# A change to a kernel

A Trainium2 kernel in Tile. Each change is traced through the code before it is run; then its result is given, and at the end why.

## The inputs

The reference program's inputs, by name, type and shape:

~~~text
L0_attn_x: float32 [4, 512, 128]
L0_attn_in_proj_w: float32 [512, 128]
L0_attn_in_proj_b: float32 [512]
L0_attn_conv_w: float32 [256, 1, 4]
L0_attn_conv_b: float32 [256]
L0_attn_dt_w: float32 [256, 256]
L0_attn_dt_b: float32 [256]
L0_attn_A_log: float32 [256, 16]
L0_attn_B_w: float32 [16, 256]
L0_attn_B_b: float32 [16]
L0_attn_C_w: float32 [16, 256]
L0_attn_C_b: float32 [16]
L0_attn_D: float32 [256]
L0_attn_out_w: float32 [128, 256]
L0_attn_out_b: float32 [128]
L0_ffn_gate_w: float32 [128, 8]
L0_ffn_gate_b: float32 [8]
L0_ffn_w1: float32 [8, 128, 512]
L0_ffn_b1: float32 [8, 512]
L0_ffn_w2: float32 [8, 512, 128]
L0_ffn_b2: float32 [8, 128]
L1_attn_w_qkv: float32 [128, 384]
L1_attn_w_proj: float32 [128, 128]
L1_attn_b_proj: float32 [128]
L1_attn_ln_gamma: float32 [128]
L1_attn_ln_beta: float32 [128]
L1_ffn_gate_w: float32 [8, 128]
L1_ffn_w1: float32 [8, 128, 704]
L1_ffn_w2: float32 [8, 704, 128]
L1_ffn_w3: float32 [8, 128, 704]
L2_attn_w_in: float32 [384, 128]
L2_attn_w_out: float32 [128, 128]
L2_attn_ln_gamma: float32 [128]
L2_attn_ln_beta: float32 [128]
L2_ffn_gate_w: float32 [128, 8]
L2_ffn_w1: float32 [8, 128, 64]
L2_ffn_b1: float32 [8, 64]
L2_ffn_w2: float32 [8, 64, 128]
L2_ffn_b2: float32 [8, 128]
L3_attn_qkv_w: float32 [384, 128]
L3_attn_qkv_b: float32 [384]
L3_attn_out_w: float32 [128, 128]
L3_attn_out_b: float32 [128]
L3_ffn_Wg: float32 [128, 16]
L3_ffn_W1: float32 [16, 128, 256]
L3_ffn_b1: float32 [16, 256]
L3_ffn_W2: float32 [16, 256, 128]
L3_ffn_b2: float32 [16, 128]
~~~

## The kernel

This version passes the check below. Parts that the changes do not touch are left out, as marked.

~~~python
import math
from contextlib import ExitStack, contextmanager
from types import SimpleNamespace
import concourse.bass as bass
import concourse.tile as tile
import ml_dtypes
import numpy as np
from concourse import mybir
from concourse._compat import with_exitstack
F32 = mybir.dt.float32
BF16 = mybir.dt.bfloat16
I32 = mybir.dt.int32
# ... lines 13 to 16 left out
DRAM = bass.MemoryType.DRAM
P = 128
B, L, D = 4, 512, 128
N = B * L
NC = N // P
EPS = 1e-5
NEG = -1e10
H, HD = 16, 8
# ... lines 25 to 27 left out
PARTS, FAR, SHIFT = 6, 6 * HD, 60
INNER, STATE, KCONV = 256, 16, 4
E0, FF0 = 8, 512
NF0 = FF0 // P
E1, FF1 = 4, 704
NF1 = (FF1 + P - 1) // P
SLOT = 256
TILES0, TILES1 = ((2 * N - e) // SLOT + e for e in (E0, E1))
E2, FF2 = 8, 64
E3, FF3 = 16, 256
CAP3 = math.ceil(1.25 * N / E3)
SLOTS = E3 * CAP3
NSC = SLOTS // P
_COLS = {}
_at = 0
for _name, _n in (
    ("in_b", 4), ("conv_w", 2 * KCONV), ("conv_b", 2), ("dt_b", 2), ("A_log", 2 * STATE), ("D", 2),
    ("B_b", 1), ("C_b", 1), ("b1_2", E2 // 2), ("b1_3", E3 * 2), ("b2_3", E3), ("q_b", 1), ("k_b", 1),
):
    _COLS[_name] = (_at, _n)
    _at += _n
NCOLS = _at
_ROWS = {n: i for i, n in enumerate(("out_b0", "b_proj1", "gamma1", "beta1", "gamma2", "beta2", "v_b3", "out_b3", "gate_b0"))}
_CST = {}
# ... lines 52 to 58 stand in the diff
NCST = _at
_RT = {}
_at = 0
for _name, _n in (("before", P), ("ones", P), ("tile", TILES0), ("full", N // SLOT), ("carry", E0 * NC), ("part", 1)):
    _RT[_name] = (_at, _n)
    _at += _n
NRT = _at
def _constants():
    f = np.float32
    c = np.zeros((P, NCST), f)
    def put(name, v):
        at, n = _CST[name]
        c[:, at : at + n] = v
    i = np.arange(P)
    put("ident", np.eye(P))
    rot = np.zeros((P, P))
    for d in range(0, P, 2):
        rot[d + 1, d] = -1.0
        rot[d, d + 1] = 1.0
    put("rot", rot)
    put("tri", i[None, :] < i[:, None])
    for name, e in (("tri8", 8), ("tri4", 4)):
# ... lines 81 to 87 stand in the diff
        ("full", SLOT * np.arange(N // SLOT)), ("carry", np.tile(np.arange(NC) > 0, E0)),
        ("part", i[:, None]),
    ):
        at, n = _RT[name]
        route[:, at : at + n] = v
    th = np.repeat(f(1000.0) ** (f(-2.0) * np.arange(1, HD // 2 + 1, dtype=f) / f(HD)), 2).astype(f)
    args = np.arange(1, L + 1, dtype=f)[:, None] * th[None, :]
    rope = np.stack([np.tile(fn(args.astype(np.float64)).T, (H, 1)) for fn in (np.cos, np.sin)], axis=1).astype(f)
    kb = np.zeros((P, L), f)
    qb = np.zeros((P, NG, 2, L), f)
    pos = np.arange(L)
# ... lines 99 to 108 left out
                for m in range(2):
                    slope = 0.5 ** (4 * g + 2 * m + j)
                    qb[r, g, m] = sign * slope * (pos // P - b) * P
                    qb[r + 1, g, m] = sign * slope * (pos % P)
                    qb[r + 2, g, m] = -sign * slope
    dist = -np.abs(i[:, None] - i[None, :])
    diag = dist[:, None, :] * (0.5 ** np.arange(H))[None, :, None]
    mask = np.where(i[None, :] <= i[:, None], 0.0, NEG)
    b = np.concatenate([np.eye(P)[:, None], mask[:, None], diag], axis=1).astype(ml_dtypes.bfloat16)
    sel2 = np.zeros((PARTS, E2, E2, FF2), f)
    sel2[:3] = np.eye(E2)[None, :, :, None]
# ... lines 120 to 125 stand in the diff
    out = {"x": a["L0_attn_x"].reshape(N, D)}
    def t(x):
        return np.ascontiguousarray(x)
    def chunked(x, n):
        return t(x.reshape(n, P, -1).transpose(1, 0, 2))
    cols = np.zeros((P, NCOLS), f)
    def put(name, v):
        at, n = _COLS[name]
        cols[: v.shape[0], at : at + n] = v.reshape(v.shape[0], n)
    put("in_b", chunked(a["L0_attn_in_proj_b"], 4))
    put("conv_w", chunked(a["L0_attn_conv_w"].reshape(INNER, KCONV), 2))
    put("conv_b", chunked(a["L0_attn_conv_b"], 2))
    put("dt_b", chunked(a["L0_attn_dt_b"], 2))
    alog = a["L0_attn_A_log"].reshape(2, 4, 4, 8, STATE)
    put("A_log", t(alog.transpose(4, 3, 0, 2, 1)).reshape(P, 2 * STATE))
    put("D", chunked(a["L0_attn_D"], 2))
    for name in ("B_b", "C_b"):
        put(name, np.repeat(a[f"L0_attn_{name}"], 8)[:, None])
    put("b1_2", chunked(a["L2_ffn_b1"].reshape(-1), E2 // 2))
    put("b1_3", chunked(a["L3_ffn_b1"].reshape(-1), E3 * 2))
    put("b2_3", a["L3_ffn_b2"].T)
    qkv3 = a["L3_attn_qkv_w"].reshape(H, 3, HD, D)
    b3 = a["L3_attn_qkv_b"].reshape(H, 3, HD)
    for name, k in (("q_b", 0), ("k_b", 1)):
        put(name, b3[:, k].reshape(P, 1))
    out["cols"] = cols
    rows = np.zeros((len(_ROWS), D), f)
    for name, v in (
        ("out_b0", a["L0_attn_out_b"]), ("b_proj1", a["L1_attn_b_proj"]), ("gamma1", a["L1_attn_ln_gamma"]),
        ("beta1", a["L1_attn_ln_beta"]), ("gamma2", a["L2_attn_ln_gamma"]), ("beta2", a["L2_attn_ln_beta"]),
        ("v_b3", b3[:, 2].reshape(-1)), ("out_b3", a["L3_attn_out_b"]), ("gate_b0", a["L0_ffn_gate_b"]),
    ):
        rows[_ROWS[name], : v.size] = v
    out["rows"] = rows.reshape(1, -1)
    gates = [a["L0_ffn_gate_w"], a["L1_ffn_gate_w"][:E1].T, a["L2_ffn_gate_w"], a["L3_ffn_Wg"]]
    out["gates"] = t(np.concatenate(gates, axis=1))
    out["m_in"] = t(a["L0_attn_in_proj_w"].T)
    out["m_dt"] = chunked(a["L0_attn_dt_w"].T, 2)
    bc = np.concatenate([np.repeat(a["L0_attn_B_w"], 8, axis=0), np.repeat(a["L0_attn_C_w"], 8, axis=0)])
    out["m_bc"] = chunked(bc.T, 2)
    out["m_out"] = chunked(a["L0_attn_out_w"].T, 2)
    def attn(i, q, k, v, o):
        out[f"a{i}_qk"] = t(np.stack([q.reshape(D, D).T, k.reshape(D, D).T], axis=1))
        out[f"a{i}_vo"] = t(np.stack([v, o], axis=1))
    w = a["L1_attn_w_qkv"].T.reshape(3, H, HD, D)
    attn(1, w[0], w[1], w[2].reshape(D, D).T, a["L1_attn_w_proj"])
    w = a["L2_attn_w_in"].reshape(3, H, HD, D)
    attn(2, w[0], w[1], w[2].reshape(D, D).T, a["L2_attn_w_out"].T)
    attn(3, qkv3[:, 0], qkv3[:, 1], qkv3[:, 2].reshape(D, D).T, a["L3_attn_out_w"].T)
    w2 = a["L0_ffn_w2"].reshape(E0, NF0, P, D).transpose(0, 2, 1, 3).reshape(E0, P, NF0 * D)
    b1 = a["L0_ffn_b1"].reshape(E0, NF0, P).transpose(0, 2, 1)
    out["f0_w"] = t(np.concatenate([a["L0_ffn_w1"], w2, b1], axis=2).reshape(E0 * P, -1))
    for i, w1, w2 in ((1, "w1", "w2"), (2, "w1", "w2"), (3, "W1", "W2")):
        out[f"f{i}_w1"], out[f"f{i}_w2"] = a[f"L{i}_ffn_{w1}"], a[f"L{i}_ffn_{w2}"]
    pad = NF1 * P - FF1
    w1, w3 = (np.pad(out.pop("f1_w1") if n == "w1" else a["L1_ffn_w3"], ((0, 0), (0, 0), (0, pad))) for n in ("w1", "w3"))
    w2 = np.pad(out.pop("f1_w2"), ((0, 0), (0, pad), (0, 0))).reshape(-1, NF1, P, D).transpose(0, 2, 1, 3)
    w13 = np.stack([w.reshape(-1, D, NF1, P) for w in (w1, w3)], axis=3)
    out["f1_w"] = t(np.concatenate([w13.reshape(-1, D, 2 * NF1 * P), w2.reshape(-1, P, NF1 * D)], axis=2).reshape(-1, 3 * NF1 * P))
    out["f0_b2"], out["f2_b2"] = a["L0_ffn_b2"], a["L2_ffn_b2"]
    return out
@with_exitstack
def kernel_body(ctx: ExitStack, tc: tile.TileContext, ap: dict):
    nc = tc.nc
    act, dve, pool, pe = nc.scalar, nc.vector, nc.gpsimd, nc.tensor
    cpool = ctx.enter_context(tc.tile_pool(name="const", bufs=1))
    keep = ctx.enter_context(tc.tile_pool(name="keep", bufs=1))
    small = ctx.enter_context(tc.tile_pool(name="small", bufs=2))
    dram = ctx.enter_context(tc.tile_pool(name="dram", bufs=1, space=DRAM))
    psum = {}
# ... lines 196 to 210 stand in the diff
    for i in range(4):
        nc.sync.dma_start(out=x[:, 4 * i : 4 * i + 4, :], in_=xv[:, 4 * i : 4 * i + 4, :])
    cst = cpool.tile([P, NCST], F32, name="cst")
    nc.sync.dma_start(out=cst, in_=ap["c_main"])
    cols = cpool.tile([P, NCOLS], F32, name="cols")
    nc.sync.dma_start(out=cols, in_=ap["cols"])
    rows = cpool.tile([P, len(_ROWS), D], F32, name="rows")
    nc.sync.dma_start(out=rows.rearrange("p r d -> p (r d)"), in_=ap["rows"].to_broadcast([P, len(_ROWS) * D]))
    gates = cpool.tile([P, E0 + E1 + E2 + E3], F32, name="gates")
    nc.sync.dma_start(out=gates, in_=ap["gates"])
    own_bf = cpool.tile([P, 2 + H, P], BF16, name="own_bf")
# ... lines 222 to 225 left out
    def const(name):
        at, n = _CST[name]
        return cst[:, at : at + n]
    def col(name, i=0):
        at, _ = _COLS[name]
        return cols[:, at + i : at + i + 1]
    def row(name, n=4):
        r = _ROWS[name]
        return rows[:, r : r + 1, :].to_broadcast([P, n, D])
    ident = const("ident")
    zero = cpool.tile([P, D], F32, name="zero")
    pool.memset(zero, 0.0)
    xs = dram.tile([TILES0 * SLOT, D], F32, name="xs")
    pool.dma_start(
        out=xs.rearrange("(p k) d -> p k d", p=P), in_=zero[:, None, :].to_broadcast([P, TILES0 * SLOT // P, D])
# ... lines 241 to 247 left out
    def norm_stats(src):
        st = small.tile([P, NC, 6], F32, tag="ln_st", name="ln_st")
        mv = small.tile([P, NC, 2], F32, tag="ln_mv", name="ln_mv")
        for c in range(NC):
            dve.bn_stats(out=st[:, c, :], in_=src[:, c, :])
            dve.bn_aggr(out=mv[:, c, :], in_=st[:, c, :])
# ... lines 254 to 256 left out
        act.activation(sd, mv[:, :, 1], AF.Sqrt, bias=eps)
# ... lines 258 to 265 left out
    def normalize(dst, src, stats=None, chunks=range(NC)):
        mv, r = stats or norm_stats(src)
        for c in chunks:
            dve.tensor_scalar(dst[:, c, :], src[:, c, :], mv[:, c, 0:1], r[:, c : c + 1], ALU.subtract, ALU.mult)
    def transpose_chunks(dst, src, n, first=0):
        for q in range(first // 4, n // 4):
            pt = bank("py" if q % 2 and n == NC else "bank")
            for i in range(4):
                pe.transpose(pt[:, i * P : (i + 1) * P], src[:, 4 * q + i, :], ident)
            (act.copy if q % 2 else dve.tensor_copy)(dst[:, q * 512 : (q + 1) * 512], pt)
# ... lines 276 to 280 left out
    class Places:
# ... lines 282 to 286 left out
        def add(self, key, stages, after=None, gap=1, first=False):
            self.chains.append([self.now, key, stages, after, gap, not first])
        def waits(self, *keys):
            return any(c[1] in keys for c in self.chains)
        def work(self):
            for c in sorted(self.chains, key=lambda c: (c[5], c[0])):
                if c[0] <= self.now and not self.waits(c[3]):
                    got = next(c[2], None)
# ... lines 295 to 301 left out
        def need(self, key):
            while self.waits(key):
                for c in list(self.chains):
                    if c[1] == key:
                        self.need(c[3])
                        for _ in c[2]:
                            pass
                        self.end(c)
        def aside(self):
            if self.beside:
                got = next(self.beside[0], 0)
                if got == 0:
                    self.beside.pop(0)
                    got = None
                self.needs = got
        def place(self, second=False):
            bank_left = True
            for job in sorted(self.jobs, key=lambda j: j[0]):
                if job[0] <= self.now and bank_left:
                    got = next(job[1], None)
# ... lines 322 to 335 left out
    places = Places()
    def rows_norm(dst, src):
        st = small.tile([P, 4, 6], F32, tag="r_st", name="r_st")
        mv = small.tile([P, 4, 2], F32, tag="r_mv", name="r_mv")
        for c in range(4):
            dve.bn_stats(out=st[:, c, :], in_=src[:, c, :])
            dve.bn_aggr(out=mv[:, c, :], in_=st[:, c, :])
# ... lines 343 to 346 left out
        act.activation(r, ve, AF.Ln)
        act.activation(r, r, AF.Exp, scale=-0.5)
# ... lines 349 to 372 left out
    def exp_shifted(lg, e):
        mx = small.tile([P, NC], F32, tag="g_mx", name="g_mx")
        dve.tensor_reduce(mx, lg, AX.X, ALU.max)
        ex = small.tile([P, NC, e], F32, tag=f"g_ex{e}", name=f"g_ex{e}", bufs=1)
# ... lines 377 to 379 left out
    def over_sum(dst, v, e, of=None):
# ... lines 381 to 384 left out
    def top2(v, e, scratch):
# ... lines 386 to 394 left out
        sel = small.tile([P, NC, e], F32, tag="t2_sel", name="t2_sel")
# ... lines 396 to 398 left out
    def weighted_bias(acc, cw, b2, e, fp):
# ... lines 400 to 409 left out
    def moe0_gate(xnT, scratch):
# ... lines 411 to 414 left out
        sel = top2(lg, E0, scratch)
        ex = exp_shifted(lg, E0)
        dve.tensor_tensor(ex, ex, sel, ALU.mult)
        cw = small.tile([P, NC, E0], F32, tag="cw", name="cw")
        over_sum(cw, ex, E0)
        yield sel, cw
    class Routed:
# ... lines 422 to 429 left out
        def route(self, sel, cw):
            rp, wp, ne, tiles = self.rp, self.wp, self.e, self.tiles
# ... lines 432 to 445 left out
            last = upto.rearrange("p (e c) -> p e c", e=ne)[:, :, NC - 1]
# ... lines 447 to 491 left out
            dve.tensor_scalar(et, et, float(P), table_of("part"), ALU.mult, ALU.add)
            same = wp.tile([P, tiles], F32, name="same")
# ... lines 494 to 499 left out
        def scatter(self, rows):
            for c in range(NC):
                for a in range(2):
                    pool.indirect_dma_start(
                        out=xs[:, :], out_offset=self.at(a, c), in_=rows[:, c, :], in_offset=None,
                        bounds_check=self.tiles * SLOT - 1, oob_is_err=False,
                    )
                    yield "free"
        def load(self, k):
            if k < self.tiles:
                pool.indirect_dma_start(
                    out=self.w[k % len(self.w)], out_offset=None, in_=self.weights,
                    in_offset=bass.IndirectOffsetOnAxis(ap=self.expert[:, k : k + 1], axis=0),
# ... lines 513 to 518 left out
        def turned(self, k, copy):
            pt = bank()
            for h in range(2):
                pe.transpose(pt[:, h * P : (h + 1) * P], self.x[k][:, h, :], ident)
            self.x[k] = self.fp.tile([P, SLOT], F32, tag="xT", name="xT", bufs=2)
            copy(self.x[k], pt[:, :SLOT])
        def output(self, k, at, nf):
            h, w = self.h.pop(k), self.w[k % len(self.w)]
            py = bank("py")
            for i in range(2):
                cs = slice(i * P, (i + 1) * P)
                for f in range(nf):
                    pe.matmul(py[:, cs], h[:, f, cs], w[:, at + f * P : at + (f + 1) * P], start=(f == 0), stop=(f == nf - 1))
            yt = self.fp.tile([P, 2 * D], F32, tag="yt", name="yt", bufs=2)
            act.copy(yt, py[:, : 2 * D])
# ... lines 534 to 557 left out
        def gather(self, to, a, c):
            pool.indirect_dma_start(
                out=to, out_offset=None, in_=self.ys[:, :], in_offset=self.at(a, c),
                bounds_check=self.tiles * SLOT - 1, oob_is_err=False,
            )
    class Routed0(Routed):
        def __init__(self, fp):
            super().__init__(0, E0, TILES0, FF0 + NF0 * D + NF0, 3, fp, fp)
            self.fp = fp
        def hidden(self, k):
            w = self.w[k % len(self.w)]
            h = self.h[k] = self.fp.tile([P, NF0, SLOT], F32, tag="h", name="h", bufs=2)
            for f in range(0, NF0, 2):
                ph = bank()
                for g in (f, f + 1):
                    pe.matmul(ph[:, (g - f) * SLOT : (g - f + 1) * SLOT], w[:, g * P : (g + 1) * P], self.x[k], start=True, stop=True)
                for g in (f, f + 1):
                    b1 = w[:, FF0 + NF0 * D + g : FF0 + NF0 * D + g + 1]
                    act.activation(h[:, g, :], ph[:, (g - f) * SLOT : (g - f + 1) * SLOT], AF.Gelu, bias=b1)
    class Routed1(Routed):
        def __init__(self, rp, wp, s, xnT, rows):
            super().__init__(1, E1, TILES1, 3 * NF1 * P, 3, rp, wp)
            self.s, self.xnT, self.rows = s, xnT, rows
        def stages(self):
            while not places.over.issuperset((0, b) for b in range(B)):
                yield "free"
            lg, pv = gate_logits(E0, E1, self.xnT)
            act.copy(lg, pv)
            for q in range(4):
                cs = slice(4 * q, 4 * q + 4)
                pool.tensor_copy(self.rows[:, cs, :], self.s[:, cs, :])
            yield "dve"
            ex = exp_shifted(lg, E1)
            yield "dve"
            over_sum(ex, ex, E1)
            yield "dve"
            sel = top2(ex, E1, lambda sh: self.wp.tile(sh, F32, tag="t2", name="t2", bufs=2))
            yield "dve"
            dve.tensor_tensor(ex, ex, sel, ALU.mult)
            cw = small.tile([P, NC, E1], F32, tag="cw", name="cw")
            over_sum(cw, ex, E1)
            yield "dve"
            yield from self.route(sel, cw)
            for got in self.scatter(self.rows):
                yield got
                yield got
            for k in range(2):
                self.load(k)
                yield "free"
        def run(self, fp):
            self.fp = fp
            w13 = lambda k: self.w[k % len(self.w)][:, : 2 * NF1 * P].rearrange("p (f m j) -> p f m j", m=2, j=P)
            self.load(2)
            self.turned(0, dve.tensor_copy)
            for k in range(TILES1):
                h = self.h[k] = fp.tile([P, NF1, SLOT], F32, tag="h", name="h", bufs=2)
                wk = w13(k)
                for f in range(0, NF1, 2):
# ... lines 616 to 621 left out
                    act.activation(h[:, f : f + 2, :], ph[:, :, :SLOT], AF.Silu)
                    table[0] = "silu"
                    dve.tensor_tensor(h[:, f : f + 2, :], h[:, f : f + 2, :], ph[:, :, SLOT:], ALU.mult)
                    if f == 0 and k:
                        self.output(k - 1, 2 * NF1 * P, NF1)
                        self.load(k + 2)
                    if f == 2 and k + 1 < TILES1:
                        self.turned(k + 1, dve.tensor_copy)
                    places.now += 1
                    places.place()
            self.output(TILES1 - 1, 2 * NF1 * P, NF1)
    def layer0(ctx0, mp, fp, s_out, acc, xnT):
        w_in = mp.tile([P, 2 * INNER], F32, name="w_in")
        nc.sync.dma_start(out=w_in, in_=ap["m_in"])
        w_bc = mp.tile([P, 2, 2 * P], F32, name="w_bc")
        nc.sync.dma_start(out=w_bc, in_=ap["m_bc"])
        w_dt = mp.tile([P, 2, INNER], F32, name="w_dt")
        nc.sync.dma_start(out=w_dt, in_=ap["m_dt"])
        w_out = mp.tile([P, 2, D], F32, name="w_out")
# ... lines 641 to 651 stand in the diff
        def project_in(b):
            ts = slice(b * L, (b + 1) * L)
            t = batch[b]
            t["xc"] = mp.tile([P, 2, L], F32, tag="xc", name="xc", bufs=2)
            t["sz"] = mp.tile([P, 2, L], F32, tag="sz", name="sz", bufs=2)
            for o in range(2):
                px = bank()
# ... lines 659 to 673 stand in the diff
                pe.matmul(pz, w_in[:, zo : zo + P], xnT[:, ts], start=True, stop=True)
                act.activation(t["sz"][:, o, :], pz, AF.Silu, bias=col("in_b", 2 + o))
        def step_size(b, o):
            t = batch[b]
# ... lines 678 to 737 stand in the diff
            hc = st[n]["hc"] = sp.tile([P, L], F32, tag="hc", name="hc", bufs=6)
            pool.tensor_tensor(hc, h, batch[tiles[n][0]]["C"], ALU.mult)
        def sum_states(k):
            b, o, m, _ = tiles[4 * k]
# ... lines 742 to 757 stand in the diff
                cs = slice(i * P, (i + 1) * P)
                for o in range(2):
                    pe.matmul(po[:, cs], batch[b][f"yz{o}"][:, cs], w_out[:, o, :], start=(o == 0), stop=(o == 1))
            return lambda: dve.tensor_tensor(
# ... lines 762 to 769 stand in the diff
        def exp_ln():
            act.preload_act_table_set("natural_log_exp_and_others")
# ... lines 772 to 786 stand in the diff
        def turns(*bs):
            for b in bs:
                places.add((0, b), turn(b, s_out, acc, xnT), after=("y0", b))
        engines = {mybir.EngineType.PE, mybir.EngineType.Activation, mybir.EngineType.DVE, mybir.EngineType.Pool}
        with tc.manual_schedule(engines=engines | {mybir.EngineType.SP}):
            exp_ln()
            act.activation(A, cols[:, at : at + n], AF.Exp)
            stats = norm_stats(x)
            dve.tensor_scalar(A, A, -1.0, None, ALU.mult)
# ... lines 796 to 847 stand in the diff
                if n == DONE:
                    for k in range(B):
                        places.add(("y0", k), ex.results(k, acc, room, True), after=("y0", k - 1))
                    turns(0, 1)
                if r == 10 and b:
# ... lines 853 to 861 stand in the diff
                    sum_states(n // 4 - 1)
                while later.get(n):
                    fn, args = later[n].pop(0)
                    fn(*args)
                for _ in range(2):
                    places.work()
            sum_states(last // 4 - 1)
            while any(later.values()):
                now += 1
                while later.get(now):
                    fn, args = later[now].pop(0)
                    fn(*args)
            back(B - 1)()
            for k in range(B):
# ... lines 876 to 878 left out
    def attention(i, hp, lp, xnT, pads, vaug, s_io, done=lambda b: None):
        wqk = hp.tile([P, 2, P], F32, tag="wqk", name="wqk", bufs=2)
        nc.sync.dma_start(out=wqk, in_=ap[f"a{i}_qk"])
        wvo = hp.tile([P, 2, D], F32, tag="wvo", name="wvo", bufs=2)
# ... lines 883 to 889 left out
        if i == 3:
            qbs = hp.tile([P, 1], F32, name="qbs")
            dve.tensor_scalar(qbs, col("q_b"), QSCALE, None, ALU.mult)
        dense = {}
        groups = [(b, g) for b in range(B) for g in range(NG)]
        last = len(groups)
        st = [{} for _ in groups]
        outs = {}
        def pair(lhs, rhs, n, m, blk, lo, hi, rows, own):
            ps = wide()
            cs = slice(blk * P, (blk + 1) * P)
            for j in range(2):
                r = slice(64 * j, 64 * j + rows)
# ... lines 903 to 911 left out
        def values(b):
            vt = vaug[b % 2]
            pv = bank()
            for c in range(4):
                cs = slice(b * L + c * P, b * L + (c + 1) * P)
                pe.matmul(pv[:, c * P : (c + 1) * P], xnT[:, cs], wvo[:, 0, :], start=True, stop=True)
            if i == 3:
                vb = hp.tile([P, 4, D], F32, tag="room", name="room", bufs=2)
# ... lines 920 to 923 left out
            act.copy(vt[:, :, :, :HD], vsrc)
        def split(t, d, b):
            alone = i == 1 and b == 0
            tt = dve.tensor_tensor if alone else pool.tensor_tensor
            cp = dve.tensor_copy if i == 2 else act.copy
            cp(d[:, :, 0, :], t)
            tt(t, t, d[:, :, 0, :], ALU.subtract)
            yield
            cp(d[:, :, 1, :], t)
            tt(d[:, 0, 2, :], t[:, 0, :], d[:, 0, 1, :], ALU.subtract)
            tt(d[:, 1, 3, :], t[:, 1, :], d[:, 1, 1, :], ALU.subtract)
            cp(d[:, 0, 3:5, :], d[:, 0, 0:1, :].to_broadcast([P, 2, L]))
            cp(d[:, 1, 2:6:3, :], d[:, 1, 0:1, :].to_broadcast([P, 2, L]))
# ... lines 937 to 940 left out
        def project(b):
            places.need((i - 1, b))
            ts = slice(b * L, (b + 1) * L)
            w = wide()
            for m in range(2):
                pe.matmul(w[:, m, :], wqk[:, m, :], xnT[:, ts], start=True, stop=True)
            t = hp.tile([P, 2, L], F32, tag="qk", name="qk")
            if i == 3:
                act.activation(t[:, 0, :], w[:, 0, :], AF.Identity, bias=qbs, scale=QSCALE)
                act.activation(t[:, 1, :], w[:, 1, :], AF.Identity, bias=col("k_b"))
            else:
                act.activation(t[:, 0, :], w[:, 0, :], AF.Identity, scale=QSCALE)
                act.copy(t[:, 1, :], w[:, 1, :])
# ... lines 954 to 957 left out
            if i == 2:
                cos, sin = (rope[:, m : m + 1, :].to_broadcast([P, 2, L]) for m in range(2))
# ... lines 960 to 962 left out
                for m in range(2):
                    pe.matmul(w[:, m, :], const("rot"), t[:, m, :], start=True, stop=True)
# ... lines 965 to 969 left out
            parts.insert(0, (t, hp.tile([P, 2, PARTS, L], BF16, tag="parts", name="parts")))
            dense[b] = {}
            for kk, (_, d) in zip((("q", "k"), ("qr", "kr")), parts):
                dense[b].update({k: d[:, m].rearrange("p s t -> p (s t)") for m, k in enumerate(kk)})
            splits = [split(t, d, b) for t, d in parts]
            for _ in range(3):
                for sp in splits:
                    next(sp)
                yield 0
        def spread(n):
            b, g = groups[n]
            for kind in kinds:
# ... lines 982 to 985 left out
                st[n][kind] = pad
        def first_pass(n, qc, m):
            s = st[n]
            hi = (qc + 1) * P if causal else L
            ps = pair(s["q"], s["k"], n, m, qc, 0, hi, SHIFT if i == 3 else FAR, i != 2)
            if i == 2:
# ... lines 992 to 994 left out
                act.activation(e, ps, AF.Exp)
                dve.tensor_reduce(s["den"][:, qc, 2 * m : 2 * m + 2], e, AX.X, ALU.add)
            else:
                if qc == 0 and m == 0:
                    s["nm"] = hp.tile([P, 4, 4], F32, tag="nm", name="nm", bufs=2)
                dve.tensor_reduce(s["nm"][:, qc, 2 * m : 2 * m + 2], ps[:, :, :hi], AX.X, ALU.max, negate=True)
        def shift(n):
# ... lines 1002 to 1011 left out
            rows = hp.tile([12, L], BF16, tag="rows", name="rows", bufs=2)
# ... lines 1013 to 1024 left out
                s[kc] = hp.tile([P, 4, L], F32, tag="at", name="at", bufs=3)
# ... lines 1026 to 1139 left out
        act.activation(e, e, AF.Exp, scale=-1.0)
        act.activation(e, e, AF.Ln, bias=1.0)
        act.activation(e, e, AF.Exp, scale=-1.0)
# ... lines 1143 to 1157 left out
    def moe2(fp, xnT, acc, done):
        w1 = fp.tile([P, E2, FF2], F32, name="w1")
# ... lines 1160 to 1162 left out
        b2 = fp.tile([PARTS * E2, D], BF16, name="b2")
# ... lines 1164 to 1167 left out
        part = fp.tile([PARTS * E2, D], BF16, name="part")
# ... lines 1169 to 1174 left out
        while not places.over.issuperset((1, b) for b in range(B)):
# ... lines 1176 to 1179 left out
        ex = exp_shifted(lg, E2)
# ... lines 1181 to 1185 left out
        sel = top2(ex, E2, lambda sh: halves.pop())
# ... lines 1187 to 1190 left out
        cw = small.tile([P, NC, E2], F32, tag="cw", name="cw")
# ... lines 1192 to 1200 left out
        for tb in range(4):
            ts = slice(tb * L, (tb + 1) * L)
            pt = psum["one"].tile([P, 2 * L], BF16, tag="bank", name="bank", bufs=psum["bufs"]["bank"])
            rows = PARTS * E2
# ... lines 1205 to 1226 left out
            for i in range(4):
                cs = slice(i * P, (i + 1) * P)
                py = bank()
# ... lines 1230 to 1236 left out
    def moe3(rp, xn, xnT, y, done):
        while not places.over.issuperset((2, b) for b in range(B)):
# ... lines 1239 to 1250 left out
        ex = exp_shifted(lg, E3)
# ... lines 1252 to 1256 left out
        dve.tensor_tensor(ex, ex, const("iota")[:, None, :].to_broadcast([P, NC, E3]), ALU.mult)
# ... lines 1258 to 1260 left out
        pt = bank()
        pe.transpose(pt[: 2 * NC, :P], ve.rearrange("p a c -> p (a c)"), ident)
        veT = rp.tile([2 * NC, P], F32, name="veT")
        act.copy(veT, pt[: 2 * NC, :P])
        ved = dram.tile([2 * NC, P], F32, name="ved")
        nc.sync.dma_start(out=ved, in_=veT)
        vr, er = (rp.tile([P, SLOTS], F32, tag="long", name="long", bufs=2)[:, :N] for _ in range(2))
        flat = ved.rearrange("(a c) p -> a (c p)", a=2)
        nc.sync.dma_start(out=vr, in_=flat[0:1, :].to_broadcast([P, N]))
        nc.sync.dma_start(out=er, in_=flat[1:2, :].to_broadcast([P, N]))
        for _ in range(4):
# ... lines 1272 to 1276 left out
        same = rp.tile([P, N], BF16, name="same")
        for c in range(NC):
# ... lines 1279 to 1291 left out
            dve.scalar_tensor_tensor(
                tie, tie, 1.0, const("tri"), ALU.mult, ALU.mult, accum_out=rk[:, c, 2:3]
# ... lines 1294 to 1302 left out
        slot = rp.tile([P, NC], I32, name="slot")
        dve.tensor_copy(slot, sf)
        yield "free"
        def at_slot(c):
            return bass.IndirectOffsetOnAxis(ap=slot[:, c : c + 1], axis=0)
# ... lines 1308 to 1314 left out
        def load(e):
            if e < E3:
                w1 = rp.tile([P, FF3], F32, tag="w1", name="w1", bufs=2)
                nc.sync.dma_start(out=w1, in_=ap["f3_w1"][e])
                w2 = rp.tile([P, 2, D], F32, tag="w2", name="w2", bufs=3)
                nc.sync.dma_start(out=w2, in_=ap["f3_w2"][e].rearrange("(f p) d -> p f d", p=P))
                w[e] = (w1, w2)
        load(0)
        for _ in range(4):
# ... lines 1324 to 1333 left out
        for q in range(NSC // 4):
            pt = bank()
            for i in range(4):
                pe.transpose(pt[:, i * P : (i + 1) * P], pieces[q][:, i, :], ident)
# ... lines 1338 to 1344 left out
        def hidden(e):
            load(e + 1)
            ph = bank()
            pv = ph[:, : 2 * CAP3].rearrange("p (f s) -> p f s", f=2)
            es = slice(e * CAP3, (e + 1) * CAP3)
# ... lines 1350 to 1352 left out
            for f in range(2):
                act.activation(xb[:, f, :], pv[:, f, :], AF.Identity, bias=col("b1_3", 2 * e + f))
# ... lines 1355 to 1363 left out
        def gate(e):
            xb, u = hid[e]
            dve.scalar_tensor_tensor(xb, u, 1.0, xb, ALU.add, ALU.mult)
        def output(e):
            xb, _ = hid.pop(e)
            py = bank()
            for f in range(2):
                pe.matmul(py[:, :CAP3], w[e][1][:, f, :], xb[:, f, :], start=(f == 0), stop=(f == 1))
            dve.tensor_scalar(oT[:, e * CAP3 : (e + 1) * CAP3], py[:, :CAP3], 0.5, col("b2_3", e), ALU.mult, ALU.add)
        for e in range(E3 + 2):
            if e < E3:
                hidden(e)
            if 1 <= e <= E3:
                squash(e - 1)
                gate(e - 1)
            if e >= 2:
                output(e - 2)
            yield
        for q in range(NSC // 4):
            pt = bank()
            for i in range(4):
                pe.transpose(pt[:, i * P : (i + 1) * P], oT[:, q * 512 + i * P : q * 512 + (i + 1) * P], ident)
            og = rp.tile([P, 4, D], F32, tag="og", name="og", bufs=2)
            dve.tensor_copy(og.rearrange("p c d -> p (c d)"), pt)
            nc.sync.dma_start(out=obuf.rearrange("(c p) d -> p c d", p=P)[:, 4 * q : 4 * q + 4, :], in_=og)
            yield
        for c in range(NC):
            pool.indirect_dma_start(
                out=y[:, c, :], out_offset=None, in_=obuf[:, :], in_offset=at_slot(c),
                bounds_check=SLOTS - 1, oob_is_err=False,
            )
            if c % 4 == 3:
                done(c // 4)
# ... lines 1397 to 1407 stand in the diff
        pads = {k: blocks(hp, k) for k in ("q", "k")}
        for t in (*vaug, *(t for g in pads["q"] for t in g)):
            pool.memset(t, 0.0)
        for g in pads["k"]:
            for t in g:
                nc.sync.dma_start(out=t, in_=ap["c_kb"])
        for t in vaug:
            pool.memset(t[:, :, :, SUM : SUM + 1], 1.0)
        def room():
            return hp.tile([P, 4, D], F32, tag="room", name="room", bufs=2)
# ... lines 1418 to 1428 left out
        with ExitStack() as to3, tc.manual_schedule(engines=engines):
            rp = to3.enter_context(tc.tile_pool(name="route1", bufs=1))
            with tc.tile_pool(name="moe1w", bufs=1) as wp:
                routed = Routed1(rp, wp, s, xnT, acc)
                experts_done = []
                def end1(b):
                    places.add(("post", b), post_rows(1, s, b))
                    if experts_done:
                        places.add((1, b), turn(b, s, acc, xnT), after=("post", b))
                a1 = attention(1, hp, None, xnT, pads, vaug, s, end1)
                for _ in a1.first:
                    pass
# ... lines 1441 to 1449 left out
                with tc.tile_pool(name="moe1", bufs=1) as fp:
                    routed.run(fp)
            experts_done.append(True)
            use_exp()
            lp = to3.enter_context(tc.tile_pool(name="attn2", bufs=1))
            fp = to3.enter_context(tc.tile_pool(name="moe2", bufs=1))
            pads.update({k: blocks(lp, k) for k in ("qr", "kr")})
            def turn2(b):
                yield from post_rows(2, s, b)
                yield from turn(b, s, acc, xnT)
            def end2(b):
                places.add((2, b), turn2(b), after=("y2", b), gap=int(b < B - 1))
            done2 = both(end2)
            a2 = attention(2, hp, lp, xnT, pads, vaug, s, done2)
            for b in range(B):
                places.add(("y", b), routed.results(b, acc, room), after=("y", b - 2))
            for b in range(2):
                places.need(("post", b))
                places.add((1, b), turn(b, s, acc, xnT), after=("y", b), first=b == 0)
            def experts2(b):
                places.add(("y2", b), silu(b, acc, room()))
                done2(b)
            others = moe2(fp, xnT, acc, experts2)
            next(others)
            for k in range(PAUSE, a1.steps):
                a1.step(k)
                if k == a1.steps - 15:
                    places.add("first2", a2.first, after=(1, 0), gap=0, first=True)
# ... lines 1478 to 1482 left out
            done3 = both(lambda b: end_layer3(b, s, acc))
            a3 = attention(3, hp, None, xnT, pads, vaug, s, done3)
            for k in range(a2.steps):
# ... lines 1486 to 1488 left out
                if k == a2.steps - 12:
                    places.add("first3", a3.first, after=(2, 0), gap=0, first=True)
# ... lines 1491 to 1499 left out
            with tc.tile_pool(name="moe3", bufs=1) as rp:
                places.beside.append(moe3(rp, s, xnT, acc, done3))
# ... lines 1502 to 1509 left out
def kernel(**inputs):
    import concourse.bacc as bacc
    from concourse.bass_utils import run_bass_kernel_spmd
    arrays = _layout({k: np.asarray(v) for k, v in inputs.items()}) | _constants()
# ... lines 1514 to 1523 left out
    return r.results[0]["out_dram"].reshape(B, L, D)
~~~

## The check

Each version is built for the chip and then run in the instruction-level simulator with its race detector on. The run must end, and the outputs must be finite and agree with the reference within bounds. A version can fail by a data race, a semaphore race, a deadlock, NaN or inf, wrong values, a read of memory that it has not written, or a refusal by the build. The simulator fills memory that was never written with NaN and refuses most reads of bytes that still belong to an earlier tile. Tile gives a tile its slot at its first write; tiles of one tag take their slots in the order in which the code first writes them, while other ready work may be reordered; a deadlock over slots is found when the kernel is built.

## Change 1, to the kernel above

~~~diff
--- before.py
+++ after.py
@@ -52,7 +52,7 @@
 _at = 0
 for _name, _n in (
     ("ident", P), ("rot", P), ("tri", P), ("tri8", 64), ("tri4", 16),
-    ("iota", E3), ("ysel", P),
+    ("iota", E3),
 ):
     _CST[_name] = (_at, _n)
     _at += _n
@@ -81,7 +81,10 @@
         k = np.arange(e)
         put(name, (k[None, :] < k[:, None]).reshape(1, -1))
     put("iota", np.arange(E3)[None, :] - E3)
-    put("ysel", (np.arange(32)[None, None, :] == 8 * np.arange(4)[None, :, None] + i[:, None, None] % 8).reshape(P, P))
+    m8 = 8 * np.arange(4)
+    ysel = np.arange(32)[None, None, :] == m8[None, :, None] + i[:, None, None] % 8
+    onto = i[:, None, None] % 32 == m8[None, :, None] + i[None, None, :] % 8
+    scan = np.concatenate([ysel.reshape(P, P), onto.reshape(P, 4 * P)], axis=1).astype(f)
     route = np.zeros((P, NRT), f)
     for name, v in (
         ("before", i[:, None] < i[None, :]), ("ones", 1.0), ("tile", np.arange(TILES0)),
@@ -120,6 +123,7 @@
     pick2 = np.repeat(np.eye(3, dtype=f)[[0, 1, 0, 2, 1, 0]], E2, axis=0)
     bf = ml_dtypes.bfloat16
     return {"c_main": c, "c_rope": rope, "c_kb": kb.astype(bf), "c_qb": qb.astype(bf), "c_own": b, "c_pick2": pick2, "c_route": route,
+            "c_scan": scan,
             "c_sel2": sel2.reshape(PARTS * E2, E2 // 2, P).astype(bf)}
 def _layout(a):
     f = np.float32
@@ -196,15 +200,15 @@
     def wide():
         return psum["wide"].tile([P, 2, 512], F32, tag="wide", name="wide")
     def bank(tag="bank"):
-        tag = tag if psum["split"] else "bank"
+        tag = tag if tag in psum["bufs"] else "bank"
         return psum["one"].tile([P, 512], F32, tag=tag, name=tag, bufs=psum["bufs"].get(tag, 2))
     @contextmanager
-    def banks(name, wides, split=False, **bufs):
+    def banks(name, wides, **bufs):
         with ExitStack() as st:
             if wides:
                 psum["wide"] = st.enter_context(tc.tile_pool(name=f"{name}w", bufs=wides, space=PSUM))
             psum["one"] = st.enter_context(tc.tile_pool(name=f"{name}o", bufs=2, space=PSUM))
-            psum.update(split=split, bufs=bufs)
+            psum.update(bufs=bufs)
             yield
     x = keep.tile([P, NC, D], F32, name="x")
     xv = ap["x"].rearrange("(c p) d -> p c d", p=P)
@@ -641,11 +645,19 @@
         nc.sync.dma_start(out=w_out, in_=ap["m_out"])
         b2 = fp.tile([E0, D], F32, name="b2", bufs=1)
         nc.sync.dma_start(out=b2, in_=ap["f0_b2"])
-        ddd = dram.tile([B, 2, P, 2 * L], F32, name="ddd")
+        dxd = dram.tile([B, 2, P, L], F32, name="dxd")
         xpad = [mp.tile([P, L + KCONV - 1], F32, name=f"xpad{o}") for o in range(2)]
         for t in xpad:
             pool.memset(t[:, : KCONV - 1], 0.0)
-        ysel = const("ysel").rearrange("p (m r) -> p m r", r=32)
+        sums = mp.tile([P, 5 * P], F32, name="sums")
+        nc.sync.dma_start(out=sums, in_=ap["c_scan"])
+        ysel = sums[:, :P].rearrange("p (m r) -> p m r", r=32)
+        onto = sums[:, P:].rearrange("p (m r) -> p m r", r=P)
+        diag = mp.tile([P, 2, KCONV + 1, P], F32, name="diag")
+        for o in range(2):
+            for k in range(KCONV):
+                pool.tensor_scalar(diag[:, o, k, :], ident, col("conv_w", o * KCONV + k), None, ALU.mult)
+            pool.tensor_scalar(diag[:, o, KCONV, :], ident, col("D", o), None, ALU.mult)
         at, n = _COLS["A_log"]
         A = mp.tile([P, n], F32, name="A")
         batch = [{} for _ in range(B)]
@@ -659,15 +671,15 @@
                 pe.matmul(px, w_in[:, o * P : (o + 1) * P], xnT[:, ts], start=True, stop=True)
                 act.activation(xpad[o][:, KCONV - 1 :], px, AF.Identity, bias=col("in_b", o))
         def convolve(b, o):
-            xo = batch[b]["xc"][:, o, :]
-            dve.tensor_scalar(xo, xpad[o][:, :L], col("conv_w", o * KCONV), col("conv_b", o), ALU.mult, ALU.add)
-            for k in range(1, KCONV):
-                dve.scalar_tensor_tensor(xo, xpad[o][:, k : k + L], col("conv_w", o * KCONV + k), xo, ALU.mult, ALU.add)
+            pc = bank()
+            for k in range(KCONV):
+                pe.matmul(pc, diag[:, o, k, :], xpad[o][:, k : k + L], start=k == 0, stop=k == KCONV - 1)
+            return pc
         def silus(b):
             ts = slice(b * L, (b + 1) * L)
             t = batch[b]
             for o in range(2):
-                act.activation(t["xc"][:, o, :], t["xc"][:, o, :], AF.Silu)
+                act.activation(t["xc"][:, o, :], convolve(b, o), AF.Silu, bias=col("conv_b", o))
             for o in range(2):
                 pz = bank()
                 zo = (2 + o) * P
@@ -678,60 +690,67 @@
             pd = bank()
             for k in range(2):
                 pe.matmul(pd, w_dt[:, k, o * P : (o + 1) * P], t["xc"][:, k, :], start=(k == 0), stop=(k == 1))
-            dd = mp.tile([P, 2, L], F32, tag="dd", name="dd")
             u = mp.tile([P, L], F32, tag="u", name="u")
             act.activation(u, pd, AF.Identity, bias=col("dt_b", o))
             ee = mp.tile([P, L], F32, tag="ee", name="ee")
             act.activation(ee, u, AF.Abs)
             act.activation(ee, ee, AF.Exp, scale=-1.0)
+            w1 = mp.tile([P, L], F32, tag="w1", name="w1")
+            act.activation(w1, ee, AF.Identity, bias=1.0)
             ll = mp.tile([P, L], F32, tag="ll", name="ll")
-            act.activation(ll, ee, AF.Ln, bias=1.0)
+            act.activation(ll, w1, AF.Ln)
             yield
-            w1 = mp.tile([P, L], F32, tag="w1", name="w1")
-            dve.tensor_scalar(w1, ee, 1.0, -1.0, ALU.add, ALU.add)
+            dve.scalar_tensor_tensor(w1, w1, 1.0, ee, ALU.subtract, ALU.subtract)
             yield
-            pool.tensor_tensor(w1, ee, w1, ALU.subtract)
-            pool.tensor_tensor(ll, ll, w1, ALU.add)
+            pool.tensor_tensor(ll, ll, w1, ALU.subtract)
             yield
-            dve.scalar_tensor_tensor(dd[:, 0, :], u, 0.0, ll, ALU.max, ALU.add)
+            dt = t[f"dt{o}"] = mp.tile([P, L], F32, tag="dt", name="dt", bufs=2)
+            dve.scalar_tensor_tensor(dt, u, 0.0, ll, ALU.max, ALU.add)
             yield
-            pool.tensor_tensor(dd[:, 1, :], dd[:, 0, :], t["xc"][:, o, :], ALU.mult)
-            pool.dma_start(out=ddd[b, o], in_=dd.rearrange("p a t -> p (a t)"))
+            dx = mp.tile([P, L], F32, tag="dx", name="dx")
+            pool.tensor_tensor(dx, dt, t["xc"][:, o, :], ALU.mult)
+            pool.dma_start(out=dxd[b, o], in_=dx)
             yield
-        def project_c(b):
+        def project_bc(b, m, name):
             t = batch[b]
             pc = bank()
             for k in range(2):
-                pe.matmul(pc, w_bc[:, k, P:], t["xc"][:, k, :], start=(k == 0), stop=(k == 1))
-            t["C"] = mp.tile([P, L], F32, tag="C", name="C", bufs=2)
-            act.activation(t["C"], pc, AF.Identity, bias=col("C_b"))
+                pe.matmul(pc, w_bc[:, k, m * P : (m + 1) * P], t["xc"][:, k, :], start=(k == 0), stop=(k == 1))
+            t[name] = mp.tile([P, L], F32, tag=name, name=name)
+            act.activation(t[name], pc, AF.Identity, bias=col(f"{name}_b"))
         def inputs(b):
             t = batch[b]
-            t["B"] = bank("B")
-            for k in range(2):
-                pe.matmul(t["B"], w_bc[:, k, :P], t["xc"][:, k, :], start=(k == 0), stop=(k == 1))
-            act.activation(t["B"], t["B"], AF.Identity, bias=col("B_b"))
+            t["Bp"] = bank("B")
+            act.copy(t["Bp"], t["B"])
         tiles = [(b, o, m, q) for b in range(B) for o in range(2) for m in range(4) for q in range(4)]
         st = [{} for _ in tiles]
         last = len(tiles)
-        def fetch(n, part, bufs):
+        def fetch(n):
             if n < last:
                 b, o, m, q = tiles[n]
-                r = st[n][part] = sp.tile([P, L], F32, tag=f"rep{part}", name=f"rep{part}", bufs=bufs)
+                r = st[n]["dx"] = sp.tile([P, L], F32, tag="dx", name="dx", bufs=AHEAD + 1)
                 d0 = 32 * q + 8 * m
-                rows8 = ddd[b, o, d0 : d0 + 8, part * L : (part + 1) * L]
-                nc.sync.dma_start(out=r, in_=rows8[None, :, :].to_broadcast([STATE, 8, L]))
+                nc.sync.dma_start(out=r, in_=dxd[b, o, d0 : d0 + 8, :][None, :, :].to_broadcast([STATE, 8, L]))
+        def decays(n):
+            if n < last:
+                for k in (n, n + 1):
+                    b, o, m, q = tiles[k]
+                    r = st[k]["dt"] = bank("rep")
+                    qs = slice(32 * q, 32 * q + 32)
+                    pe.matmul(r, onto[qs, m, :], batch[b][f"dt{o}"][qs, :], start=True, stop=True)
+                for k in (n, n + 1):
+                    decay(k)
         def decay(n):
             if n < last:
-                dA = st[n]["dA"] = sp.tile([P, L], F32, tag="dA", name="dA", bufs=LEAD + 2)
+                dA = st[n]["dA"] = sp.tile([P, L], F32, tag="dA", name="dA", bufs=LEAD + 3)
                 c = n % 32
-                act.activation(dA, st[n][0], AF.Exp, scale=A[:, c : c + 1])
+                act.activation(dA, st[n].pop("dt"), AF.Exp, scale=A[:, c : c + 1])
         def drive(n):
             if n < last:
                 if n % 32 == 0:
                     inputs(n // 32)
                 dBx = st[n]["dBx"] = bank("dBx")
-                dve.tensor_tensor(dBx, batch[tiles[n][0]]["B"], st[n][1], ALU.mult)
+                dve.tensor_tensor(dBx, batch[tiles[n][0]]["Bp"], st[n]["dx"], ALU.mult)
         def scan(n):
             h = sp.tile([P, L], F32, tag="hs", name="hs", bufs=2)
             dve.tensor_tensor_scan(h, st[n]["dA"], st[n]["dBx"], 0.0, ALU.mult, ALU.add)
@@ -742,16 +761,16 @@
             t = batch[b]
             if m == 0:
                 t["y"] = bank("y")
+                pe.matmul(t["y"], diag[:, o, KCONV, :], t["xc"][:, o, :], start=True, stop=False)
             for q in range(4):
-                pe.matmul(t["y"][32 * q : 32 * q + 32, :], ysel[:, m, :], st[4 * k + q]["hc"], start=m == 0, stop=m == 3)
+                pe.matmul(t["y"][32 * q : 32 * q + 32, :], ysel[:, m, :], st[4 * k + q]["hc"], start=False, stop=m == 3)
                 st[4 * k + q].clear()
             if m == 3:
                 after(2, gated, b, o)
         def gated(b, o):
             t = batch[b]
             yz = t[f"yz{o}"] = mp.tile([P, L], F32, tag=f"yz{o}", name=f"yz{o}")
-            dve.scalar_tensor_tensor(yz, t["xc"][:, o, :], col("D", o), t["y"], ALU.mult, ALU.add)
-            pool.tensor_tensor(yz, yz, t["sz"][:, o, :], ALU.mult)
+            dve.tensor_tensor(yz, t["y"], t["sz"][:, o, :], ALU.mult)
         def back(b):
             po = bank()
             for i in range(4):
@@ -762,8 +781,8 @@
                 s_out[:, 4 * b : 4 * b + 4, :], po.rearrange("p (c d) -> p c d", d=D), row("out_b0"), ALU.add
             )
         LEAD, AHEAD = 5, 4
-        FIRST = 46
-        DONE = FIRST + (TILES0 + 1) // 2 * 5 + 2
+        FIRST = 32
+        DONE = FIRST + (TILES0 + 1) // 2 * 6 - 1
         later, now = {}, 0
         def after(steps, fn, *args):
             later.setdefault(now + steps, []).append((fn, args))
@@ -772,15 +791,15 @@
             table[0] = "exp"
         def in_stages(b, o):
             stages = step_size(b, o)
-            for k in range(5):
+            for k in (0, 2, 3, 4, 5):
                 after(k, next, stages)
         def experts(k):
             pair = [n for n in (k, k + 1) if n < TILES0]
             for n in pair:
                 after(0, ex.turned, n, act.copy)
                 after(1, ex.hidden, n)
-                after(2 + n - k, ex.output, n, FF0, NF0)
-                after(1 + 2 * (n - k), ex.load, n + 2)
+                after(3 + n - k, ex.output, n, FF0, NF0)
+                after(1 + 3 * (n - k), ex.load, n + 2)
             after(1, exp_ln)
         def room():
             return fp.tile([P, 4, D], F32, tag="room", name="room", bufs=2)
@@ -796,52 +815,51 @@
             normalize(s_out, x, stats, range(4))
             transpose_chunks(xnT, s_out, 4)
             project_in(0)
-            normalize(s_out, x, stats, range(4, NC))
-            convolve(0, 0)
-            transpose_chunks(xnT, s_out, NC, 4)
-            convolve(0, 1)
-            sp = ctx0.enter_context(tc.tile_pool(name="scan", bufs=1))
             silus(0)
             exp_ln()
+            normalize(s_out, x, stats, range(4, NC))
+            transpose_chunks(xnT, s_out, NC, 4)
+            sp = ctx0.enter_context(tc.tile_pool(name="scan", bufs=1))
             for _ in step_size(0, 0):
                 pass
-            project_c(0)
+            for m, name in enumerate("BC"):
+                project_bc(0, m, name)
             ex = Routed0(fp)
             gate = moe0_gate(xnT, lambda sh: fp.tile(sh, F32, tag="h", name="t2", bufs=2))
             next(gate)
-            for n in range(LEAD + AHEAD):
-                fetch(n, 0, AHEAD)
-                if n == LEAD - 1:
-                    sel, cw = next(gate)
-                if n >= AHEAD - 1:
-                    decay(n - AHEAD + 1)
-                if n < AHEAD:
-                    fetch(n, 1, AHEAD + 1)
-            places.add("route", (1 for _ in ex.route(sel, cw)))
-            places.add("rows", ex.scatter(s_out), after="route")
+            for n in range(AHEAD):
+                fetch(n)
+            for n in range(0, LEAD + 1, 2):
+                decays(n)
+            inputs(0)
+            sel, cw = next(gate)
+            for _ in ex.route(sel, cw):
+                pass
+            rows = ex.scatter(s_out)
+            for _ in range(4):
+                next(rows)
+            places.add("rows", rows)
             drive(0)
             for n in range(last):
                 now = n
                 b, r = divmod(n, 32)
                 if n == 0:
                     in_stages(0, 1)
-                    after(2, weighted_bias, acc, cw, b2, E0, fp)
+                    after(4, weighted_bias, acc, cw, b2, E0, fp)
                 if b + 1 < B:
-                    if r == 4:
+                    if r == 6:
                         after(0, project_in, b + 1)
-                        after(2, convolve, b + 1, 0)
-                        after(4, convolve, b + 1, 1)
-                    if r in (11, 15):
-                        in_stages(b + 1, (r - 11) // 4)
-                    if r == 19:
-                        after(0, project_c, b + 1)
+                    if r in (11, 24):
+                        in_stages(b + 1, (r - 11) // 13)
+                    if r in (19, 21):
+                        after(0, project_bc, b + 1, (r - 19) // 2, "BC"[(r - 19) // 2])
                 places.now += 1
                 if n == FIRST - 3:
                     places.need("rows")
                     for k in range(2):
                         ex.load(k)
-                if n >= FIRST and (n - FIRST) % 5 == 0 and (n - FIRST) // 5 * 2 < TILES0:
-                    experts((n - FIRST) // 5 * 2)
+                if n >= FIRST and (n - FIRST) % 6 == 0 and (n - FIRST) // 6 * 2 < TILES0:
+                    experts((n - FIRST) // 6 * 2)
                 if r == 9 and b + 1 < B:
                     after(0, silus, b + 1)
                     after(0, exp_ln)
@@ -853,9 +871,9 @@
                     after(0, lambda b: after(3, back(b)), b - 1)
                     if b - 1 == 2:
                         after(6, turns, 2)
-                fetch(n + LEAD + AHEAD, 0, AHEAD)
-                fetch(n + AHEAD, 1, AHEAD + 1)
-                decay(n + LEAD + 1)
+                fetch(n + AHEAD)
+                if n % 2 == 0:
+                    decays(n + LEAD + 1)
                 drive(n + 1)
                 scan(n)
                 if n % 4 == 1 and n > 3:
@@ -1397,11 +1415,11 @@
     s = keep.tile([P, NC, D], F32, name="s")
     acc = keep.tile([P, NC, D], F32, name="acc")
     xnT = keep.tile([P, N], F32, name="xnT")
-    with banks("l0", 0, True, bank=3, py=1, dBx=2, B=1, y=1):
+    with banks("l0", 0, bank=2, rep=2, dBx=2, B=1, y=1):
         with tc.tile_pool(name="moe0", bufs=2) as fp, tc.tile_pool(name="mamba", bufs=1) as mp:
             with ExitStack() as ctx0:
                 layer0(ctx0, mp, fp, s, acc, xnT)
-    with banks("l1", 3, True, bank=1, py=1), tc.tile_pool(name="heads", bufs=1) as hp:
+    with banks("l1", 3, bank=1, py=1), tc.tile_pool(name="heads", bufs=1) as hp:
         vaug = [hp.tile([P, 4, H, 32], F32, name=f"vaug{n}") for n in range(2)]
         def blocks(p, kind):
             return [[p.tile([P, L], BF16, name=f"{kind}{g}{m}") for m in range(2)] for g in range(NG)]
~~~

### Trace

1. The diff, in order.
- `_CST` drops `ysel`. `_constants` builds `ysel` and `onto` into `scan`, [128, 640], returned as `c_scan`.
- `bank` picks its tag by `tag in psum["bufs"]`; `banks` loses `split`.
- `layer0` setup: `ddd` becomes `dxd`; new tiles `sums` and `diag` in `mp`.
- `convolve`: DVE chain becomes four matmuls into a `bank` tile; `silus` reads that PSUM with bias `conv_b`.
- `step_size`: `dd` goes; `dt` (tag `dt`, `bufs=2`) and `dx` come; `w1` arithmetic is rearranged.
- `project_c` becomes `project_bc(b, m, name)` with tags `B` and `C` in `mp`; `inputs` copies B into PSUM tag `B`.
- `fetch` loads only dx; `decays` makes dt replicas in PSUM tag `rep`; `dA` has 8 slots.
- `sum_states` starts y with a `diag` matmul; `gated` loses its pool multiply.
- Schedule numbers change: `FIRST`, `DONE`, `in_stages`, `experts`, prologue and loop.
- The `banks(...)` calls for `l0` and `l1` change; the bank counts change for `l0` only.

2. PSUM total for `l0`: `bank=2, rep=2, dBx=2, B=1, y=1` gives 8 banks, and each tile is 512 fp32, one bank. `bank("py")` in `output` falls to tag `bank`, because `py` is absent from `bufs`. For `l1`, three wide tiles take 6 banks and `bank` and `py` take 2. No other `banks(...)` call is printed. The space closes.

3. Do the new constants select the right rows? `onto[i, m, c]` is 1 where `i % 32 == 8*m + c % 8`. With rows `qs`, output partition c receives dt row `32*q + 8*m + c % 8`. `fetch` broadcasts `d0 : d0 + 8` with `d0 = 32*q + 8*m` over 16 states, so partition c holds the same channel. `ysel` keeps its old formula. `sums` is loaded by `nc.sync.dma_start(out=sums, in_=ap["c_scan"])` before any matmul reads it. The indices agree.

4. Are the `decays` matmuls legal? Operands start at partitions 0, 32, 64 or 96, which the Trainium skill's tensor engine page allows as row tile positions. Tiles n and n+1 come from different row tiles, and the PSUM page warns about different row tiles writing one bank at once. Both are held live together: two matmuls are written, then two `decay` reads. With `rep=2` they sit in different banks, and a later tile takes a bank only after ACT has read it. This closes.

5. y accumulation. At `m == 0` the diag matmul has `start=True` over all 128 partitions and 512 columns, so the bits of all four quadrants are cleared and then set. The sixteen following matmuls use `start=False` and add. The next o begins four steps later, while `gated` reads after two steps, so the single `y` bank turns over. No other group shares that bank.

6. Operand placement. `dve.tensor_tensor(dBx, ...["Bp"], st[n]["dx"])` has one PSUM input. `gated` has `y` in PSUM and `sz` in SBUF. `decay` is ACT from PSUM to SBUF. The pool `tensor_scalar` lines read `ident` and `cols`, both SBUF. The GpSimd engine touches no PSUM.

7. Softplus: `w1 = 1 + ee`, `ll = Ln(w1)`, then `w1 = (w1 - 1) - ee`, and `ll - w1` equals the old `ll + (ee - (w1 - 1))`. `step_size` yields five times, and `for k in (0, 2, 3, 4, 5)` makes five `next` calls, so the generator never runs out.

8. Slots of `dA`: at loop n, even, `decays(n + 6)` writes n+6 and n+7 before `scan(n)`. Live tiles are n to n+7, which is 8, equal to `LEAD + 3`. The prologue makes 0 to 5 and trip n=0 makes 6 and 7. At the end, n=120 makes 126 and 127, and n=122 is refused by `n < last`. `dx` in `sp` has 5 slots: `fetch(n + 4)` reuses the slot of n-1, which `drive` read two trips earlier.

9. Slots of `dt`: two. dt(b+1, 0) is written at r=15 (11 + 4) and replaces dt(b, 0), whose last use is `decays` of tiles 14 and 15 at r=8. dt(b+1, 1) is written at r=28 (24 + 4) and replaces dt(b, 1), last used by `decays(30)` at r=24. Both come after the last reader in program order. This closes.

10. Slots of `B` and `C` in SBUF: `t[name] = mp.tile([P, L], F32, tag=name, name=name)` gives no `bufs`, and the pool is `tc.tile_pool(name="mamba", bufs=1) as mp`. Each tag therefore has one slot. The removed line for C had `bufs=2`.
For B: B(0) is read only by `inputs(0)` in the prologue, and B(1) is written at r=19. B(1) is read by `drive(32)` at n=31, before B(2) at n=51. One slot suffices.

11. For C, is the single slot free at the next write? C(0) is written in the prologue. Its readers are `pool.tensor_tensor(hc, h, batch[tiles[n][0]]["C"], ALU.mult)` for n = 0 to 31. C(1) is written by `project_bc(1, 1, "C")`, queued with `after(0, ...)` at r=21 and run by `while later.get(n)` after `scan(21)`. So the ACT `activation(t["C"], pc, ...)` for batch 1 stands in the code between `scan(21)` and `scan(22)`, while tiles 22 to 31 still have to read C(0).

12. Can those readers finish while that ACT instruction waits? The slot is released only after the hc multiply of tile 31. That needs `scan(31)`, which needs dA(31). At n=20 `decays(26)` wrote dA 26 and 27. dA 28 and 29 come from `decays(28)` at n=22, and 30 and 31 from `decays(30)` at n=24. Both are ACT `Exp` instructions after the C(1) activation in ACT order. The PSUM page gives the ScalarE queue as strict FIFO, and the loop stands inside `tc.manual_schedule(engines=...)` with `Activation` in the set. Taken at its name, that fixes the ACT order as written.

13. The cycle: C(1) activation waits for hc(31); hc(31) waits for scan(31); scan(31) waits for dA(31); dA(31) is behind the C(1) activation on ACT. DVE gets no further than scan(27). Could a different handle avoid it? `batch[0]["C"]` and `batch[1]["C"]` are distinct tiles of one tag, so the new write needs the old slot. Nothing breaks the cycle.

14. Remaining places. `silus` takes `bank` tiles one after another, each read by ACT immediately. PSUM tag `B`: `inputs(1)` at n=31 overwrites after `drive(31)` at n=30 has read it, and ACT has no later work that DVE needs for that. `route` is now run through before `scatter`, so the scattered slots exist. No earlier failure appears.

15. Weighing: arithmetic, PSUM banks, row tiles and the other rotations close. The one-slot `C` fails at batch 0, step 21, under ACT order as written. The only reservation is that `manual_schedule` is known here by name; if ACT work could be reordered, the C(1) write might be delayed past dA(31). The forecast is a slot deadlock, found when the kernel is built.

Verdict before the run: it deadlocks (chance of passing: 6 in 100).

### Result

The version deadlocked.

~~~text
DeadlockException: Deadlock detected!
Tile C_902 (needed by I-903, InstActivation from kernel.py::720) is waiting for a slot of tag 'C' (without tag= or offset=, a tile's tag is its name) of pool 'mamba' (bufs=1); all of that tag's slots are held by C_281.
Tile rep_939 (needed by I-940, InstMatmult from kernel.py::740) is waiting for a slot of tag 'rep' (without tag= or offset=, a tile's tag is its name) of pool 'l0o' (bufs=2); all of that tag's slots are held by rep_909, rep_911.
Tile hc_997 (needed by I-998, InstTensorTensor from kernel.py::758) is waiting for a slot of tag 'hc' (without tag= or offset=, a tile's tag is its name) of pool 'scan' (bufs=6); all of that tag's slots are held by hc_880, hc_891, hc_921, hc_932, hc_951, hc_974.
If the tiles on a line above must be live at the same time, raise bufs= for their tag or give some of them another tag.
  line 1539, in kernel: with tile.TileContext(nc) as tc:
~~~

## Trying a fix

Steps 11 to 13 found it: `C_902` is the batch 1 write, `C_281` the batch 0 tile holding the one `C` slot. `rep_909` and `rep_911` belong to `decays(28)`, `rep_939` to `decays(30)`, `hc_997` to tile 26. C needs two slots again; B needs one.

~~~diff
--- before.py
+++ after.py
@@ -717,5 +717,5 @@
             for k in range(2):
                 pe.matmul(pc, w_bc[:, k, m * P : (m + 1) * P], t["xc"][:, k, :], start=(k == 0), stop=(k == 1))
-            t[name] = mp.tile([P, L], F32, tag=name, name=name)
+            t[name] = mp.tile([P, L], F32, tag=name, name=name, bufs=1 + m)
             act.activation(t[name], pc, AF.Identity, bias=col(f"{name}_b"))
         def inputs(b):
~~~

With `m` equal to 1, C gets two slots, so C(1) is written beside C(0), and C(2) at n=53 takes C(0)'s slot long after tile 31. The `Exp` work behind it goes on. The price is 2 KiB per partition in `mp`; against the kernel before the change the layer's printed tiles then grow by about 5 KiB, whose fit the left-out lines decide. A second fault around the two `bank` slots could show, but none is found. Chance of passing: 87 in 100.

The patched version passed the check.

The run confirms that two slots for C cure the fault and that the growth of about 5 KiB, a count from printed lines, fits; the patched version was not run on a chip. It adds no order and gives up 2 KiB per partition, the saving on C. "C needs two slots again" is too strong: by the code, one slot would also do with the write moved to r=31, after the hc multiply of tile 31; no run tested that.

## Why change 1 failed

The rule comes from the code and the message: a tag with one slot cannot take a new tile until every reader of the old one has run, so no reader may depend on work queued behind the new write on its engine. The removed line for C had `bufs=2`, which protected the kernel before the change: the write for the next batch took the other slot.

On a chip. The build stops while the instructions are being ordered, so no program exists and nothing reaches a chip.

The trace in hindsight. Steps 10 to 13 decided it, and their numbers hold. Step 12 rested on reading `manual_schedule` as fixing the ACT order, a guess from the name; the message bears it out, which settles the doubt in step 15. Step 13's bound at scan(27) holds but is loose: the stage-two DVE instruction of `in_stages(1, 1)` at n=26 waits on ACT, so scan(27) is likely not reached. The one slot for B, closed in step 10, stays in the patched version.

To carry over. When an edit merges two allocations into a helper and drops a `bufs=`, count for each tag whether the next write stands before the old tile's last reader. If it does, check whether that reader needs work queued behind the write on the same engine in a manual schedule.
